# A change to a kernel

A Trainium2 kernel in raw Bass for eight cores. Each change is traced through the code before it is run; then its result is given, and at the end why.

## The inputs

The reference program's inputs, by name, type and shape, before any split over the cores:

~~~text
L0_attn_x: float32 [4, 1024, 256]
L0_attn_Wq: float32 [256, 256]
L0_attn_bq: float32 [256]
L0_attn_Wk: float32 [256, 256]
L0_attn_bk: float32 [256]
L0_attn_Wv: float32 [256, 256]
L0_attn_bv: float32 [256]
L0_attn_W1: float32 [256, 256]
L0_attn_b1: float32 [256]
L0_attn_W2: float32 [1024, 256]
L0_attn_b2: float32 [1024]
L0_attn_W3: float32 [256, 1024]
L0_attn_b3: float32 [256]
L0_ffn_Wq: float32 [256, 256]
L0_ffn_Wk: float32 [256, 256]
L0_ffn_Wv: float32 [256, 256]
L0_ffn_Wo: float32 [256, 256]
L0_ffn_g1: float32 [256]
L0_ffn_b1: float32 [256]
L0_ffn_g2: float32 [256]
L0_ffn_b2: float32 [256]
L0_ffn_Wg: float32 [256, 8]
L0_ffn_W1: float32 [8, 256, 128]
L0_ffn_W2: float32 [8, 128, 256]
~~~

## The kernel

This version passes the check below. Parts that the changes do not touch are left out, as marked.

~~~python
import math
from contextlib import ExitStack
import concourse.bass as bass
from concourse import mybir
ACT = mybir.ActivationFunctionType
ALU = mybir.AluOpType
AX = mybir.AxisListType
F32 = mybir.dt.float32
F32R = mybir.dt.float32r
BF16 = mybir.dt.bfloat16
U32 = mybir.dt.uint32
CORES = 8
P = 128
NB, S, D = 4, 1024, 256
HID = 1024
NH, DK = 16, 16
NE, EH = 8, 128
T = S // P
K = D // P
HALF = 512
C = S // HALF
TH = T // C
M2 = HID // P
LN_EPS = 1e-5
NORM_FLOOR = 1e-24
PARTS = 3
NPOS = 6
STACK = NPOS * DK
SHIFT_ROWS = 2
SLOTS = 4
VW = 32
QUARTER = HALF // 4
class LayerNorm:
    def __init__(self, sb, nc, name, mhalf, groups, once=None, twice=0):
        tiles, self.groups, self.mhalf = groups[-1].stop, groups, mhalf
        self.columns = [[0] * (g < (len(groups) if once is None else once)) + [1] * (g < twice)
                        for g in range(len(groups))]
        self.stats = sb(f"{name}_stats", [P, tiles, 6])
        self.mean_var = sb(f"{name}_mean_var", [P, tiles, 2])
        self.spread = sb(f"{name}_spread", [P, tiles, 2 if twice else 1])
        self.rstd = sb(f"{name}_rstd", [P, tiles, 2 if twice else 1])
        self.stats_done = nc.alloc_semaphore(f"{name}_stats_done")
        self.moments_done = nc.alloc_semaphore(f"{name}_moments_done")
        self.spread_done = nc.alloc_semaphore(f"{name}_spread_done")
        self.rstd_ready = nc.alloc_semaphore(f"{name}_rstd_ready")
    def tile_stats(self, dve, t, src):
        dve.bn_stats(self.stats[:, t, :], src).then_inc(self.stats_done, 1)
    def moments(self, dve, g):
        some = self.groups[g]
        dve.wait_ge(self.stats_done, some.stop)
        for t in some:
            dve.bn_aggr(self.mean_var[:, t, :], self.stats[:, t, :]).then_inc(self.moments_done, 1)
        dve.wait_ge(self.moments_done, some.stop)
        tiles = slice(some.start, some.stop)
        for u in self.columns[g]:
            scale, add = ((1.0, LN_EPS), (1.0 + LN_EPS, LN_EPS * LN_EPS))[u]
            dve.tensor_scalar(self.spread[:, tiles, u], self.mean_var[:, tiles, 1], scale, add, ALU.mult, ALU.add)\
                .then_inc(self.spread_done, 1)
    def roots(self, pool, g):
        some, columns = self.groups[g], self.columns[g]
        tiles, factors = slice(some.start, some.stop), slice(columns[0], columns[-1] + 1)
        pool.wait_ge(self.spread_done, sum(len(c) for c in self.columns[:g + 1]))
        pool.tensor_tensor(self.rstd[:, tiles, factors], self.spread[:, tiles, factors],
                           self.mhalf[:, 0:len(some) * len(columns)].rearrange("p (t u) -> p t u", u=len(columns)),
                           ALU.pow).then_inc(self.rstd_ready, 1)
    def wait_roots(self, eng, g):
        eng.wait_ge(self.rstd_ready, g + 1)
    def normalise(self, dve, t, dst, src, factor=0):
        return dve.tensor_scalar(dst, src, self.mean_var[:, t, 0:1], self.rstd[:, t, factor:factor + 1],
                                 ALU.subtract, ALU.mult)
def three_products(pe, out, w, m, first, last):
    pe.matmul(out, w[0], m[0], start=first, stop=False)
    pe.matmul(out, w[0], m[1], start=False, stop=False)
    return pe.matmul(out, w[1], m[0], start=False, stop=last)
def build(nc, a, out):
    with ExitStack() as ctx:
        def sb(name, shape, dt=F32):
            return ctx.enter_context(nc.sbuf_tensor(name, shape, dt))
        size = {F32: 4, F32R: 4, BF16: 2}
        def region(*layers):
            held, buffers = [], []
            for layer in layers:
                held.append(sum(math.prod(shape[1:]) * size[dt] for _, shape, dt in layer))
            for layer in layers[:-1]:
                with ExitStack() as layer_ctx:
                    buffers += [layer_ctx.enter_context(nc.sbuf_tensor(*buffer)) for buffer in layer]
            buffers += [sb(*buffer) for buffer in layers[-1]]
            if held[-1] < max(held):
                sb(f"{layers[-1][0][0]}_room", [P, (max(held) - held[-1]) // 4])
            return buffers
        def weight_pair(name, shape):
            hi = sb(f"{name}_hi", shape, F32R)
            lo, raw = region([(f"{name}_lo", shape, F32R)], [(f"{name}_raw", shape, F32)])
            return (hi, lo), raw
        def flat(buffer):
            return buffer[:, :, :].rearrange("p a b -> p (a b)")
        def semaphore(name):
            return nc.alloc_semaphore(name)
# ... lines 99 to 153 left out
        inv_sum = sb("inv_sum", [P, 2, TH])
        banks = ctx.enter_context(nc.psum_tensor("banks", [P, 8, HALF], F32))
        X, Y = 0, 4
# ... lines 157 to 171 left out
        q_dram = nc.dram_tensor("q_rows", [D, NPOS, HALF], BF16).ap()
        k_dram = nc.dram_tensor("k_rows", [D, NPOS, S], BF16).ap()
# ... lines 174 to 176 left out
        loaded = {n: semaphore(f"{n}_loaded") for n in weights if n != "WqkT"}
        wqk_loaded = [semaphore(f"wqk_loaded{k}") for k in range(K)]
        turn = {n: i for i, n in enumerate(loaded)}
        first_hi_cut, first_cut = semaphore("wqk_hi_cut"), semaphore("wqk_cut")
        hi_cut, later_cut = (semaphore(f"weights_{n}") for n in ("hi_cut", "later_cut"))
        def load_weights(eng, n):
            eng.dma_start(weights[n][2][:, :, :], a[n].rearrange("(k p) n -> p k n", p=P))\
                .then_inc(loaded[n], 16)
        def cut_weights_hi(act, n):
            hi, lo, raw = weights[n]
            act.wait_ge(loaded[n], 16)
            act.activation(hi[:, :, :], raw[:, :, :], ACT.Copy).then_inc(hi_cut, 1)
        def cut_weights_lo(eng, n):
            hi, lo, raw = weights[n]
            eng.wait_ge(hi_cut, turn[n] + 1)
            eng.tensor_tensor(lo[:, :, :], raw[:, :, :], hi[:, :, :].bitcast(F32), ALU.subtract)\
                .then_inc(later_cut, 1)
        def wait_weights(pe, n):
            pe.wait_ge(later_cut, turn[n] + 1)
        ident_zeroed, ident_ready = semaphore("ident_zeroed"), semaphore("ident_ready")
        consts, ones_set = semaphore("consts_loaded"), semaphore("v_ones_set")
        rows_loaded, rows_spread, rows_copied = (semaphore(f"bias_rows_{n}") for n in ("loaded", "spread", "copied"))
# ... lines 199 to 206 left out
        x_loaded = [semaphore(f"x_loaded{g}") for g in range(PAIRS)]
        x_normed = semaphore("x_normed")
        xT_ready, xT_hi, xT_lo = (semaphore(f"xT_{n}") for n in ("ready", "hi", "lo"))
        qk_ready, qk_biased = semaphore("qk_ready"), semaphore("qk_biased")
        squared, floored, rnorm_ready = semaphore("squared"), semaphore("floored"), semaphore("rnorm_ready")
        q_scaled = semaphore("q_scaled")
        v_ready, v_hi, v_lo = semaphore("v_ready"), semaphore("v_hi"), semaphore("v_lo")
        fold_ready, fold_hi, fold_lo = semaphore("fold_ready"), semaphore("fold_hi"), semaphore("fold_lo")
        w1_rows_loaded, moved = semaphore("w1_rows_loaded"), semaphore("b1_moved_steps")
        qkT_ready, qkT_hi, qkT_lo = (semaphore(f"qkT_{n}") for n in ("ready", "hi", "lo"))
        tile_ready, f32_done = semaphore("tile_ready"), semaphore("f32_done")
        hi_done, lo_done = semaphore("hi_done"), semaphore("lo_done")
        o_ready, den_inverted, o_done = semaphore("o_ready"), semaphore("den_inverted"), semaphore("o_done")
        h3_ready, h3_biased, h3_normed = semaphore("h3_ready"), semaphore("h3_biased"), semaphore("h3_normed")
        x1_done = semaphore("x1_done")
        prepared, rows_zeroed = semaphore("buffers_prepared"), semaphore("last_rows_zeroed")
        wo_last_loaded, last_ready = semaphore("wo_last_loaded"), semaphore("last_heads_ready")
        wo_added, last_added = semaphore("wo_added"), semaphore("last_heads_added")
        a_normed, z_done = semaphore("a_normed"), semaphore("z_done")
        part1_done, rest_done = semaphore("part1_done"), semaphore("rest_done")
        part2_done, part3_done = semaphore("part2_done"), semaphore("part3_done")
        unit_ready = semaphore("unit_ready")
        av_ready, av_copied, vh_ready = semaphore("av_ready"), semaphore("av_copied"), semaphore("vh_ready")
        q_loaded = [semaphore(f"q_loaded{n}") for n in range(SLOTS)]
        k_loaded = [semaphore(f"k_loaded{n}") for n in range(SLOTS)]
        shift_loaded = [semaphore(f"shift_loaded{n}") for n in range(SLOTS)]
        max_ready, max_read = semaphore("max_ready"), semaphore("max_read")
        neg_hi_done = semaphore("neg_hi_done")
        st_ready, exp_done, pv_done = semaphore("st_ready"), semaphore("exp_done"), semaphore("pv_done")
        o_copied = semaphore("o_copied")
        o_turned, inv_done, o_divided = semaphore("o_turned"), semaphore("inv_done"), semaphore("o_divided")
        aoT_ready = semaphore("aoT_ready")
        aoT_hi, aoT_lo = semaphore("aoT_hi"), semaphore("aoT_lo")
        wo_ready, m_normed = semaphore("wo_ready"), semaphore("m_normed")
        xfT_ready, xf_done, xf_hi, xf_lo = (semaphore(f"xf_{n}") for n in ("ready", "done", "hi", "lo"))
        gate_ready, choose, gap_exp_done = semaphore("gate_ready"), semaphore("choose"), semaphore("gap_exp_done")
        up_ready, up_hi, up_lo = semaphore("up_ready"), semaphore("up_hi"), semaphore("up_lo")
        down_ready, y_summed, y_normed = semaphore("down_ready"), semaphore("y_summed"), semaphore("y_normed")
        part_scaled, part_added = semaphore("part_scaled"), semaphore("part_added")
        out_done, out_stored = semaphore("out_done"), semaphore("out_stored")
        CUT_P = [0, T]
        CUT_H1 = [2 * T, 2 * T + K + M2]
        CUT_H2 = [2 * T + K, 2 * T + 2 * K + M2]
        CUT_A = 2 * (T + K + M2)
        def bank_of(n):
            if n < 2 * T:
                return X + n % 4
            for c in range(C):
                if CUT_H1[c] <= n < CUT_H1[c] + K:
                    return Y + n - CUT_H1[c]
            return Y + (n - CUT_H2[0]) % 4 if n < CUT_H1[1] else X + (n - CUT_H2[1]) % 4
        AX_BANK = (X, Y + 2)
        UNITS = ((1, 0, 0, 2), (1, 1, 0, 3), (0, 0, 0, 0), (0, 1, 0, 1), (1, 0, 1, 2), (1, 1, 1, 3))
        EARLY_UNITS = 4
        AV_BANK = (4, 5, 0, 1)
        unit_stored = [semaphore(f"unit_stored{n}") for n in range(len(UNITS))]
        def unit_parts(n):
            which, m, c, _ = UNITS[n]
            return (q_parts, k_parts)[which][:, PARTS * m:PARTS * m + PARTS, HALF * c:HALF * c + HALF]
        ST, PV, LAG = 4, 6, 3
        DIRECT = 2
        WO_BANK, LAST_BANK = 2, ((0, 1, 0, 1), (4, 5, 6, 3))
        GATE_BANK, UP_BANK, DOWN_BANK, FINAL_BANK = 6, (7, 0, 1), (2, 4), (7, 0, 1, 4)
        def last_out(n, t):
            column = D * (t // 2) if n == 0 else 0
            return banks[:, LAST_BANK[n][t], column:column + D]
        HEAD0 = 2 * TH + 1
        def step_base(j):
            return HEAD0 + (TH + 1) * j
        def transposed_step(j):
            return TH + 1 if j == 0 else step_base(j - 1) + (2 if j - 1 < NH - 2 else 1)
        xb = a["x"].rearrange("(t p) d -> p t d", p=P)
        outb = out.rearrange("(t p) d -> p t d", p=P)
        block = ctx.enter_context(nc.Block())
        @block.sync
        def _(sp):
            def store_unit(n):
                which, m, c, _ = UNITS[n]
                own = unit_parts(n)
                sources = ((own, own[:, 0:2, :], own[:, 0:1, :]) if which else
                           (own[:, 0:1, :].to_broadcast([P, 3, HALF]), own[:, 1:2, :].to_broadcast([P, 2, HALF]),
                            own[:, 2:3, :]))
                sp.wait_ge(part3_done, n + 1)
                for first, many, src in zip((0, 3, 5), (3, 2, 1), sources):
                    sp.dma_start((q_dram, k_dram)[which][P * m:P * m + P, first:first + many,
                                                         HALF * c:HALF * c + HALF], src).then_inc(unit_stored[n], 16)
            def load_stack(stack, rows, sems, j):
                sp.dma_start(stack[0:STACK, j % SLOTS, :], rows[DK * j:DK * j + DK, :, :]
                             .rearrange("r a s -> (r a) s")).then_inc(sems[j % SLOTS], 16)
            def load_shift(j):
                sp.wait_ge(max_read, transposed_step(j))
                for row, src in ((STACK, neg_hi), (STACK + 1, neg_lo)):
                    sp.dma_start(q_stack[row:row + 1, j % SLOTS, :].rearrange("o (t p) -> o t p", p=P),
                                 src[:, j % 2, :]).then_inc(shift_loaded[j % SLOTS], 16)
            def load_rows(g):
                two = slice(pairs[g].start, pairs[g].stop)
                sp.dma_start(x_in[:, two, :], xb[:, two, :]).then_inc(x_loaded[g], 16)
            load_rows(0)
# ... lines 305 to 356 left out
        def _(pool):
            pool.memset(mhalf[:, :], -0.5).then_inc(ident_zeroed, 1)
            pool.memset(ident[:, :], 0.0).then_inc(ident_zeroed, 1)
            pool.wait_ge(ident_zeroed, 2)
            pool.affine_select(out=ident[:, :], in_=ident[:, :], compare_op=ALU.not_equal, fill=1.0, base=0,
                               pattern=[[-1, P]], channel_multiplier=1).then_inc(ident_ready, 1)
            pool.memset(ones_line[:, :], 1.0).then_inc(ident_ready, 1)
# ... lines 364 to 371 left out
            for c in range(C):
                half = slice(TH * c, TH * c + TH)
                pool.wait_ge(floored, c + 1)
                pool.tensor_tensor(rnorm[:, half, :], ssq_floor[:, half, :],
# ... lines 376 to 391 left out
            def third_part(n):
                own = unit_parts(n)
                pool.wait_ge(part2_done, n + 1)
                pool.tensor_tensor(own[:, 2, :], rest32[:, n % 2, :], own[:, 1, :], ALU.subtract)\
                    .then_inc(part3_done, 1)
            for n in range(len(UNITS)):
                third_part(n)
            cut_weights_lo(pool, "Uo")
            def head_values(j):
                if j >= 2:
                    pool.wait_ge(pv_done, 4 * (j - 1))
                pool.tensor_copy(vh[:, j % 2, :, 0:DK], rows_v[:, :, DK * j:DK * j + DK]).then_inc(vh_ready, 1)
            pool.wait_ge(av_copied, T // 2)
            pool.wait_ge(prepared, 3)
            pool.memset(o_rows[:, :, D - DIRECT * DK:D], 0.0).then_inc(rows_zeroed, 1)
            for j in range(NH):
                head_values(j)
            for g in range(len(own_pairs)):
                ln_m.roots(pool, g)
            late = slice(TH // 2, TH)
            for e in range(NE - 1):
                pool.wait_ge(part_scaled, 2 * (e + 1))
                if e > 0:
                    pool.wait_ge(part_added, e)
                pool.tensor_tensor(y_rows[:, late, :], moe_part[:, e % 2, :, :], (y_rows if e else z)[:, late, :],
                                   ALU.add).then_inc(part_added, 1)
            for t in range(TH):
                ln_o.roots(pool, t)
        @block.scalar
        def _(act):
            def cut_hi(n, hi):
                act.wait_ge(f32_done, n + 1)
                act.activation(hi, f32[:, n % 2, :], ACT.Copy).then_inc(hi_done, 1)
            def make(n, bank, func, **kw):
                if n < CUT_A:
                    act.wait_ge(tile_ready, n + 1)
                if n >= 2:
                    act.wait_ge(lo_done, n - 1)
                act.activation(f32[:, n % 2, :], banks[:, bank, :], func, **kw).then_inc(f32_done, 1)
            def x_transposed_hi(c):
                for k in range(K):
                    act.wait_ge(xT_ready, K * c + k + 1)
                    act.activation(xT[0][:, k, HALF * c:HALF * c + HALF], banks[:, X + K * c + k, :], ACT.Copy)\
                        .then_inc(xT_hi, 1)
            def values_hi(n):
                act.wait_ge(v_ready, n + 1)
                act.activation(v[0][:, 2 * n:2 * n + 2, 0:D], banks[:, X + n, :].rearrange("p (u d) -> p u d", u=2),
                               ACT.Copy).then_inc(v_hi, 1)
            def qk_transposed_hi(tiles):
                for n in tiles:
                    which, c, k = 1 - n // (C * K), n // K % 2, n % K
                    act.wait_ge(qkT_ready, n + 1)
                    act.activation((qT, kT)[which][0][:, k, HALF * c:HALF * c + HALF], banks[:, Y + n % 4, :],
                                   ACT.Copy).then_inc(qkT_hi, 1)
            def scale_q(c):
                act.wait_ge(rnorm_ready, c + 1)
                for t in halves[c]:
                    act.activation(qk[:, t, 0:D], qk[:, t, 0:D], ACT.Copy, scale=rnorm[:, t, 0:1])\
                        .then_inc(q_scaled, 1)
            def probabilities(c, tiles):
                for kt in tiles:
                    n = CUT_P[c] + kt
                    make(n, bank_of(n), ACT.Exp, scale=rnorm[:, kt, 1:2])
                    cut_hi(n, wide[0][:, kt, :])
            def hidden_1(c):
                for m in range(K):
                    n = CUT_H1[c] + m
                    make(n, bank_of(n), ACT.Relu, bias=b1_moved[:, 1, m:m + 1])
                    cut_hi(n, h1T[0][:, m, :])
            def hidden_2(c):
                for m in range(M2):
                    n = CUT_H2[c] + m
                    make(n, bank_of(n), ACT.Relu, bias=b2_col[:, m:m + 1])
                    cut_hi(n, wide[0][:, m, :])
            act.dma_start(bias_line[:, :], a["bias_line"]).then_inc(rows_loaded, 16)
            act.wait_ge(rows_spread, 1)
            act.activation(bqk_row, banks[:, Y + 2, :], ACT.Copy).then_inc(rows_copied, 1)
            act.activation(bv_row, banks[:, Y + 3, 0:D], ACT.Copy).then_inc(rows_copied, 1)
            act.activation(b3_row[:, :], banks[:, Y + 3, D:2 * D], ACT.Copy).then_inc(rows_copied, 1)
            for k in range(K):
                act.wait_ge(wqk_loaded[k], 16)
                act.activation(wqk[0][:, k, :], wqk_raw[:, k, :], ACT.Copy).then_inc(first_hi_cut, 1)
            x_transposed_hi(0)
            cut_weights_hi(act, "Wv")
            cut_weights_hi(act, "W1T")
            x_transposed_hi(1)
            act.wait_ge(fold_ready, 1)
            act.activation(flat(wv[0]), banks[:, X, :], ACT.Copy).then_inc(fold_hi, 1)
            for t in range(T):
                act.wait_ge(qk_biased, t + 1)
# ... lines 482 to 508 left out
            def attention_input(c):
                for k in range(K):
                    n = CUT_A + K * c + k
                    act.wait_ge(tile_ready, n + 1)
                    make(n, AX_BANK[c] + k, ACT.Identity, bias=col["b1"][:, k:k + 1], scale=col["g1"][:, k:k + 1])
                    cut_hi(n, axT[0][:, k, HALF * c:HALF * c + HALF])
            def first_part(n):
                which, m, c, bank = UNITS[n]
                act.wait_ge(unit_ready, n + 1)
                act.activation(unit_parts(n)[:, 0, :], banks[:, bank, :], ACT.Copy,
                               scale=1.0 if which else DK ** -0.5).then_inc(part1_done, 1)
            def second_part(n):
                act.wait_ge(rest_done, n + 1)
                act.activation(unit_parts(n)[:, 1, :], rest32[:, n % 2, :], ACT.Copy).then_inc(part2_done, 1)
            def values_copied(n):
                act.wait_ge(av_ready, n + 1)
                act.activation(rows_v[:, 2 * n:2 * n + 2, :],
                               banks[:, AV_BANK[n], :].rearrange("p (u d) -> p u d", u=2), ACT.Copy)\
                    .then_inc(av_copied, 1)
            attention_input(0)
# ... lines 529 to 542 left out
            def exponential(j, kt):
                n = T * j + kt
                act.wait_ge(st_ready, n + 1)
                if j >= 2:
                    act.wait_ge(pv_done, 4 * (j - 2) + kt // 2 + 1)
                act.activation(probs[:, n % (2 * T), :], banks[:, ST + n % 2, :], ACT.Exp).then_inc(exp_done, 1)
            def copy_o(j):
                act.wait_ge(pv_done, 4 * (j + 1))
                if j >= 2:
                    act.wait_ge(o_turned, j - 1)
                act.activation(o_out[:, j % 2, :], banks[:, PV + j % 2, 0:QUARTER], ACT.Copy).then_inc(o_copied, 1)
            def attention_hi(k):
                act.wait_ge(aoT_ready, k + 1)
                act.activation(aoT[0][:, k, :], banks[:, k, :], ACT.Copy).then_inc(aoT_hi, 1)
            for j in range(NH):
                for kt in range(T):
                    exponential(j, kt)
                    if kt == LAG and j > 0:
                        copy_o(j - 1)
                    if (j, kt) in ((NH - 2, 4), (NH - 1, 1)):
                        attention_hi(j - (NH - 2))
            copy_o(NH - 1)
            for k in range(K):
                act.wait_ge(xfT_ready, k + 1)
                act.activation(xf32[:, k, :], banks[:, k, :], ACT.Identity, bias=col["b2"][:, k:k + 1],
                               scale=col["g2"][:, k:k + 1]).then_inc(xf_done, 1)
            for k in range(K):
                act.wait_ge(xf_done, k + 1)
                act.activation(xfT[0][:, k, :], xf32[:, k, :], ACT.Copy).then_inc(xf_hi, 1)
            def expert_hi(e):
                act.wait_ge(up_ready, e + 1)
                act.activation(hidden[0][:, e, :], banks[:, UP_BANK[e % 3], :], ACT.Relu).then_inc(up_hi, 1)
            def expert_scaled(e):
                act.wait_ge(down_ready, 2 * (e + 1))
                if e >= 2:
                    act.wait_ge(part_added, e - 1)
                for u in range(2):
                    act.activation(moe_part[:, e % 2, u, :], banks[:, DOWN_BANK[e % 2] + 1, D * u:D * u + D], ACT.Copy,
                                   scale=cw[:, 2 + u, e:e + 1]).then_inc(part_scaled, 1)
            act.wait_ge(choose, 6)
            act.activation(gap_exp[:, :], gap[:, :], ACT.Exp).then_inc(gap_exp_done, 1)
# ... lines 584 to 591 left out
        def _(dve):
            def cut_lo(n, hi, lo):
                dve.wait_ge(hi_done, n + 1)
                dve.tensor_tensor(lo, f32[:, n % 2, :], hi.bitcast(F32), ALU.subtract).then_inc(lo_done, 1)
            def cut_many(first, tiles, dst):
                for m in tiles:
                    cut_lo(first + m, dst[0][:, m, :], dst[1][:, m, :])
            def attention_rows(c):
                for t in halves[c]:
                    bank = banks[:, (Y, X)[c] + t % 4, :]
                    dve.wait_ge(o_ready, t + 1)
                    dve.reciprocal(rden[:, t:t + 1], bank[:, D:D + 1]).then_inc(den_inverted, 1)
                    dve.wait_ge(den_inverted, t + 1)
                    dve.tensor_scalar(tok[:, t, :], bank[:, 0:D], rden[:, t:t + 1], None, ALU.mult)\
                        .then_inc(o_done, 1)
            def values_lo(n):
                two = slice(2 * n, 2 * n + 2)
                dve.wait_ge(v_hi, n + 1)
                dve.tensor_tensor(v[1][:, two, 0:D], banks[:, X + n, :].rearrange("p (u d) -> p u d", u=2), v[0][:, two, 0:D].bitcast(F32),
                                  ALU.subtract).then_inc(v_lo, 1)
            def floor_norms(c):
                half = slice(TH * c, TH * c + TH)
                dve.wait_ge(squared, 2 * TH * (c + 1))
                dve.tensor_scalar(ssq_floor[:, half, :], ssq[:, half, :], NORM_FLOOR, None, ALU.max)\
                    .then_inc(floored, 1)
            def qk_transposed_lo(n):
                which, c, k = 1 - n // (C * K), n // K % 2, n % K
                half = slice(HALF * c, HALF * c + HALF)
                dst = (qT, kT)[which]
                dve.wait_ge(qkT_hi, n + 1)
                dve.tensor_tensor(dst[1][:, k, half], banks[:, Y + n % 4, :], dst[0][:, k, half].bitcast(F32),
                                  ALU.subtract).then_inc(qkT_lo, 1)
            def mlp_rows(c, tiles):
                for t in tiles:
                    dve.wait_ge(h3_ready, t + 1)
                    dve.tensor_tensor(tok[:, t, :], banks[:, (X, Y)[c] + t % 4, 0:D], b3_row[:, :], ALU.add)\
                        .then_inc(h3_biased, 1)
                    dve.wait_ge(h3_biased, t + 1)
                    ln_out.tile_stats(dve, t, tok[:, t, :])
            def first_residual(g):
                ln_out.wait_roots(dve, g)
                for t in pairs[g]:
                    ln_out.normalise(dve, t, tok[:, t, :], tok[:, t, :]).then_inc(h3_normed, 1)
                for t in pairs[g]:
                    dve.wait_ge(h3_normed, t + 1)
                    dve.tensor_tensor(tok[:, t, :], tok[:, t, :], x_in[:, t, :], ALU.add).then_inc(x1_done, 1)
                for t in pairs[g]:
                    dve.wait_ge(x1_done, t + 1)
                    ln_z.tile_stats(dve, t, tok[:, t, :])
                ln_z.moments(dve, g)
            def attention_input(g):
                ln_z.wait_roots(dve, g)
                for t in pairs[g]:
                    ln_z.normalise(dve, t, a_rows[:, t, :], tok[:, t, :], 1).then_inc(a_normed, 1)
            def attention_input_lo(c):
                for k in range(K):
                    half = slice(HALF * c, HALF * c + HALF)
                    cut_lo(CUT_A + K * c + k, axT[0][:, k, half], axT[1][:, k, half])
            def unit_rest(n):
                which, m, c, bank = UNITS[n]
                dve.wait_ge(part1_done, n + 1)
                if n >= 2:
                    dve.wait_ge(part3_done, n - 1)
                dve.scalar_tensor_tensor(out=rest32[:, n % 2, :], in0=banks[:, bank, :],
                                         scalar=1.0 if which else DK ** -0.5, in1=unit_parts(n)[:, 0, :],
                                         op0=ALU.mult, op1=ALU.subtract).then_inc(rest_done, 1)
            def input_moments(g):
                dve.wait_ge(x_loaded[g], 16)
                for t in pairs[g]:
                    ln_in.tile_stats(dve, t, x_in[:, t, :])
                ln_in.moments(dve, g)
            def input_rows(g):
                ln_in.wait_roots(dve, g)
                for t in pairs[g]:
                    ln_in.normalise(dve, t, xn[:, t, :], x_in[:, t, :]).then_inc(x_normed, 1)
            def x_transposed_lo(c):
                half = slice(HALF * c, HALF * c + HALF)
                for k in range(K):
                    dve.wait_ge(xT_hi, K * c + k + 1)
                    dve.tensor_tensor(xT[1][:, k, half], banks[:, X + K * c + k, :], xT[0][:, k, half].bitcast(F32),
                                      ALU.subtract).then_inc(xT_lo, 1)
# ... lines 673 to 689 left out
            for t in range(T):
                dve.wait_ge(qk_ready, t + 1)
                dve.tensor_tensor(qk[:, t, :], banks[:, Y + t % 4, :], bqk_row[:, :], ALU.add).then_inc(qk_biased, 1)
            floor_norms(0)
            floor_norms(1)
# ... lines 695 to 707 left out
            dve.wait_ge(consts, 16 * 2)
            dve.tensor_tensor(b1_moved[:, 1, :], b1_moved[:, 0, :], b1_col[:, :], ALU.add).then_inc(moved, 1)
            for n in range(2 * K, 3 * K):
                qk_transposed_lo(n)
# ... lines 712 to 753 left out
            def tile_maximum(j, q, step):
                dve.wait_ge(max_ready, step)
                dve.tensor_reduce(maxima[:, j % 2, q:q + 1], banks[:, 2 * ((step - 1) % 2):2 * ((step - 1) % 2) + 2, :],
                                  AX.XY, ALU.max).then_inc(max_read, 1)
            def negated_maxima(j):
                step = transposed_step(j)
                turned = banks[0:TH, 2 * ((step - 1) % 2), 0:P]
                dve.wait_ge(max_ready, step)
                if j >= 2:
                    dve.wait_ge(shift_loaded[(j - 2) % SLOTS], 32 * ((j - 2) // SLOTS + 1))
                dve.tensor_scalar(neg_hi[:, j % 2, :], turned, -1.0, None, ALU.mult).then_inc(neg_hi_done, 1)
                dve.wait_ge(neg_hi_done, j + 1)
                dve.scalar_tensor_tensor(out=neg_lo[:, j % 2, :], in0=turned, scalar=-1.0, in1=neg_hi[:, j % 2, :],
                                         op0=ALU.mult, op1=ALU.subtract).then_inc(max_read, 1)
            def divide_head(j):
                turned = banks[:, PV + j % 2, QUARTER:QUARTER + P].rearrange("p (u r) -> p u r", u=TH)
                dve.wait_ge(o_turned, j + 1)
                dve.reciprocal(inv_sum[:, j % 2, :], turned[:, :, DK]).then_inc(inv_done, 1)
                if j >= NH - DIRECT:
                    return
                dve.wait_ge(inv_done, j + 1)
                dve.tensor_tensor(o_rows[:, :, DK * j:DK * j + DK], turned[:, :, 0:DK],
                                  inv_sum[:, j % 2, :].unsqueeze(2).to_broadcast([P, TH, DK]), ALU.mult)\
                    .then_inc(o_divided, 1)
            def attention_lo(k):
                dve.wait_ge(aoT_hi, k + 1)
                dve.tensor_tensor(aoT[1][:, k, :], banks[:, k, :], aoT[0][:, k, :].bitcast(F32), ALU.subtract)\
                    .then_inc(aoT_lo, 1)
            def add_wo(k, two):
                rows = z[:, 2 * two:2 * two + 2, :]
                dve.wait_ge(wo_ready, 2 * k + two + 1)
                if k > 0:
                    dve.wait_ge(wo_added, two + 1)
                dve.tensor_tensor(rows, banks[:, WO_BANK + two, :].rearrange("p (t d) -> p t d", t=2), rows, ALU.add)\
                    .then_inc(wo_added, 1)
            for q in range(TH):
                tile_maximum(0, q, q + 1)
# ... lines 791 to 804 left out
                if more:
                    for q in range(1, TH - 1):
                        tile_maximum(j + 2, q, base + 2 + q)
                if j > 0:
                    divide_head(j - 1)
                if j == NH - 2:
                    dve.wait_ge(z_done, TH)
                    add_wo(0, 0)
                if more:
                    tile_maximum(j + 2, TH - 1, base + 1 + TH)
            def last_head_row(n, t):
                dve.wait_ge(inv_done, NH - DIRECT + n + 1)
                dve.wait_ge(last_ready, TH if n == 0 else TH + t + 1)
                dve.wait_ge(*((wo_added, K + t // 2 + 1), (last_added, t + 1))[n])
                dve.scalar_tensor_tensor(out=z[:, t, :], in0=last_out(n, t),
                                         scalar=inv_sum[:, n, t:t + 1], in1=z[:, t, :], op0=ALU.mult, op1=ALU.add)\
                    .then_inc(last_added, 1)
            add_wo(1, 1)
            for t in range(TH):
                last_head_row(0, t)
            divide_head(NH - 1)
            for g, some in enumerate(own_pairs):
                for t in some:
                    last_head_row(1, t)
                    dve.wait_ge(last_added, TH + t + 1)
                    ln_m.tile_stats(dve, t, z[:, t, :])
                ln_m.moments(dve, g)
            for g, some in enumerate(own_pairs):
                ln_m.wait_roots(dve, g)
                for t in some:
                    ln_m.normalise(dve, t, m_rows[:, t, :], z[:, t, :]).then_inc(m_normed, 1)
            for k in range(K):
                dve.wait_ge(xf_hi, k + 1)
                dve.tensor_tensor(xfT[1][:, k, :], xf32[:, k, :], xfT[0][:, k, :].bitcast(F32), ALU.subtract)\
                    .then_inc(xf_lo, 1)
            def after(step):
                dve.wait_ge(choose, step)
            def step(instruction):
                instruction.then_inc(choose, 1)
            def expert_lo(e):
                dve.wait_ge(up_hi, e + 1)
                dve.scalar_tensor_tensor(out=hidden[1][:, e, :], in0=banks[:, UP_BANK[e % 3], :], scalar=0.0,
                                         in1=hidden[0][:, e, :].bitcast(F32), op0=ALU.max, op1=ALU.subtract)\
                    .then_inc(up_lo, 1)
# ... lines 849 to 860 left out
            dve.wait_ge(gap_exp_done, 1)
            step(dve.tensor_scalar(gap_sum[:, :], gap_exp[:, :], 1.0, None, ALU.add))
            after(12)
            step(dve.reciprocal(share[:, :, 0], gap_sum[:, :]))
# ... lines 865 to 873 left out
            after(18)
            step(dve.tensor_tensor(cw[:, :, :], weighted[:, 0, :, :], weighted[:, 1, :, :], ALU.add))
            after(19)
            def expert_row(e, t, bank, column, ready):
                dve.wait_ge(down_ready, ready)
                if e > 0:
                    dve.wait_ge(y_summed, 2 * (e - 1) + min(t, 1) + 1)
                if t >= 2:
                    dve.wait_ge(part_added, e)
                dve.scalar_tensor_tensor(out=y_rows[:, t, :], in0=banks[:, bank, column:column + D],
                                         scalar=cw[:, t, e:e + 1], in1=(y_rows if e else z)[:, t, :],
                                         op0=ALU.mult, op1=ALU.add).then_inc(y_summed, 1)
            expert_lo(1)
            expert_lo(2)
# ... lines 888 to 892 left out
            def output_moments(t):
                expert_row(NE - 1, t, FINAL_BANK[t], 0, 2 * (NE - 1) + t + 1)
                dve.wait_ge(y_summed, 2 * (NE - 1) + t + 1)
                ln_o.tile_stats(dve, t, y_rows[:, t, :])
                ln_o.moments(dve, t)
            def output_rows(t):
                ln_o.wait_roots(dve, t)
                ln_o.normalise(dve, t, y_rows[:, t, :], y_rows[:, t, :]).then_inc(y_normed, 1)
                dve.wait_ge(y_normed, t + 1)
                dve.tensor_tensor(y_rows[:, t, :], y_rows[:, t, :], tok[:, t, :], ALU.add).then_inc(out_done, 1)
            for t in range(TH):
                output_moments(t)
# ... lines 905 to 908 left out
        def _(pe):
            def values(n):
                for u in range(2):
                    t = 2 * n + u
                    pe.wait_ge(fold_lo, 1)
                    for k in range(K):
                        mm = three_products(pe, banks[:, X + n, D * u:D * u + D],
                                            [w[:, k, P * t:P * t + P] for w in xT], [m[:, k, :] for m in wv],
                                            k == 0, k == K - 1)
                mm.then_inc(v_ready, 1)
# ... lines 919 to 931 left out
            def fold_values():
                wait_weights(pe, "Wv")
                wait_weights(pe, "W1T")
                for m in range(K):
                    for k in range(K):
                        mm = three_products(pe, banks[:, X, D * m:D * m + D], [w[:, k, P * m:P * m + P] for w in wv],
                                            [o[:, k, :] for o in w1], k == 0, k == K - 1)
                mm.then_inc(fold_ready, 1)
# ... lines 940 to 967 left out
            def transpose_o(c):
                pe.wait_ge(o_done, TH * (c + 1))
                for k in range(K):
                    if c == 1:
                        pe.wait_ge(f32_done, CUT_H2[0] + 4 + k + 1)
                    for q in range(TH):
                        mm = pe.transpose(banks[:, Y + k, P * q:P * q + P], tok[:, TH * c + q, P * k:P * k + P],
                                          ident[:, :])
                    mm.then_inc(tile_ready, 1)
# ... lines 977 to 1005 left out
            WARM = (14, 2, 3, 8)
            pe.wait_ge(ident_ready, 1)
            def transpose_x(c, many):
                for q in range(TH):
                    t = TH * c + q
                    if q == 2:
                        keep_warm(Y, many)
                    pe.wait_ge(x_normed, t + 1)
                    for k in range(K):
                        mm = pe.transpose(banks[:, X + K * c + k, P * q:P * q + P], xn[:, t, P * k:P * k + P], ident[:, :])
                        if q == TH - 1:
                            mm.then_inc(xT_ready, 1)
            def keep_warm(bank, many):
                for _ in range(many):
                    pe.transpose(banks[:, bank, 0:P], ident[:, :], ident[:, :])
# ... lines 1021 to 1063 left out
            FILL_ROWS, FILL_LOADS, FILL_MAXIMA, FILL_TAIL = (8, 3), 38, 3, (14, 3, 5)
            def fill(bank, many):
                for _ in range(many):
                    pe.matmul(banks[:, bank, :], uqk[0][:, 0, 0:P], uqk[0][:, 1, :], start=True, stop=True)
# ... lines 1068 to 1080 left out
            def project_unit(n):
                which, m, c, bank = UNITS[n]
                pe.wait_ge(lo_done, CUT_A + K * (c + 1))
                if n >= EARLY_UNITS:
                    pe.wait_ge(rest_done, n - EARLY_UNITS + 1)
                first = D * which + P * m
                for k in range(K):
                    mm = three_products(pe, banks[:, bank, :], [w[:, k, first:first + P] for w in uqk],
                                        [x[:, k, HALF * c:HALF * c + HALF] for x in axT], k == 0, k == K - 1)
                mm.then_inc(unit_ready, 1)
            def project_values(n):
                if AV_BANK[n] >= Y:
                    pe.wait_ge(h3_biased, TH + n + 1)
                else:
                    pe.wait_ge(rest_done, n + 1)
                for u in range(2):
                    t = 2 * n + u
                    for k in range(K):
                        mm = three_products(pe, banks[:, AV_BANK[n], D * u:D * u + D],
                                            [w[:, k, P * t:P * t + P] for w in axT], [m[:, k, :] for m in uv],
                                            k == 0, k == K - 1)
                mm.then_inc(av_ready, 1)
# ... lines 1103 to 1116 left out
            def max_tile(j, q, step):
# ... lines 1118 to 1121 left out
                if step <= 2:
                    pe.wait_ge((av_copied, rest_done)[step - 1], (T // 2, len(UNITS))[step - 1])
                else:
                    pe.wait_ge(max_read, step - 2)
                for c in range(C):
# ... lines 1127 to 1129 left out
            def transpose_maxima(j, need):
                step = transposed_step(j)
                pe.wait_ge(max_read, need)
                pe.transpose(banks[0:TH, 2 * ((step - 1) % 2), 0:P], maxima[:, j % 2, :], ident[:, :])\
                    .then_inc(max_ready, 1)
            def transposed_scores(j, kt):
                n, slot, rows = T * j + kt, j % SLOTS, STACK + SHIFT_ROWS
                if kt == 0:
                    pe.wait_ge(shift_loaded[slot], 32 * (j // SLOTS + 1))
                if n >= 2:
                    pe.wait_ge(exp_done, n - 1)
                pe.matmul(banks[:, ST + n % 2, :], k_stack[0:rows, slot, P * kt:P * kt + P], q_stack[0:rows, slot, :],
                          start=True, stop=True).then_inc(st_ready, 1)
            def weigh_values(j, kt):
                pe.wait_ge(exp_done, T * j + kt + 1)
                if kt == 0:
                    pe.wait_ge(vh_ready, j + 1)
                    if j >= 2:
                        pe.wait_ge(o_divided, j - 1)
                for u in range(4):
                    mm = pe.matmul(banks[VW * u:VW * u + VW, PV + j % 2, 0:QUARTER], vh[:, j % 2, kt, :],
                                   probs[:, (T * j + kt) % (2 * T), QUARTER * u:QUARTER * u + QUARTER],
                                   start=kt == 0, stop=kt == T - 1)
                if kt % 2 == 1:
                    mm.then_inc(pv_done, 1)
            def transpose_head(j):
                pe.wait_ge(o_copied, j + 1)
                pe.transpose(banks[:, PV + j % 2, QUARTER:QUARTER + P], o_out[:, j % 2, :], ident[:, :])\
                    .then_inc(o_turned, 1)
            def last_head(n):
                pe.wait_ge(wo_last_loaded, 16 * TH)
                for u in range(TH):
                    if n == 0 and u >= 2:
                        pe.wait_ge(last_ready, u - 1)
                    pe.matmul(last_out(n, u), o_out[VW * u:VW * u + DK, n, :], wo_last[VW * u:VW * u + DK, n, 0:D],
                              start=True, stop=True).then_inc(last_ready, 1)
            def wo_rows(k, two):
                pe.wait_ge(aoT_lo, k + 1)
                if k > 0:
                    pe.wait_ge(wo_added, two + 1)
                for t in (2 * two, 2 * two + 1):
                    mm = three_products(pe, banks[:, WO_BANK + two, D * (t % 2):D * (t % 2) + D],
                                        [w[:, k, P * t:P * t + P] for w in aoT], [m[:, k, :] for m in uo],
                                        True, True)
                mm.then_inc(wo_ready, 1)
            def transpose_o_rows(k):
                for u in range(TH):
                    mm = pe.transpose(banks[:, k, P * u:P * u + P], o_rows[:, u, P * k:P * k + P], ident[:, :])
                mm.then_inc(aoT_ready, 1)
            fill(PV + 1, FILL_LOADS)
            for q in range(TH):
                max_tile(0, q, q + 1)
                fill(PV + 1, FILL_MAXIMA)
            transpose_maxima(0, TH)
            for q in range(TH):
                max_tile(1, q, TH + 1 + q + 1)
                fill(PV + 1, FILL_MAXIMA)
            pe.wait_ge(prepared, 3)
            for j in range(NH):
                base, more = step_base(j), j + 2 < NH
                for kt in range(T):
                    transposed_scores(j, kt)
                    if more and kt == 0:
                        max_tile(j + 2, 0, base + 1)
                    if j + 1 < NH and kt == 1:
                        transpose_maxima(j + 1, base)
                    if more and kt >= 2 and kt % 2 == 0:
                        max_tile(j + 2, kt // 2, base + 2 + kt // 2)
                    if kt >= LAG and kt % 2 == 1:
                        weigh_values(j, kt - LAG)
                        weigh_values(j, kt - LAG + 1)
                    elif j > 0 and kt == 1:
                        weigh_values(j - 1, T - 2)
                        weigh_values(j - 1, T - 1)
                    if kt == T - 3 and j > 0:
                        transpose_head(j - 1)
                    if (j, kt) == (NH - 2, LAG):
# ... lines 1207 to 1215 left out
                    if (j, kt) == (NH - 1, 1):
                        wo_rows(0, 1)
                    if (j, kt) == (NH - 1, 4):
                        wo_rows(1, 0)
                    if (j, kt) == (NH - 1, 6):
                        wo_rows(1, 1)
                    if (j, kt) == (NH - 1, T - 1):
                        last_head(0)
            for kt in range(T - 2, T):
                weigh_values(NH - 1, kt)
            transpose_head(NH - 1)
            pe.wait_ge(exp_done, NH * T)
            pe.wait_ge(inv_done, NH - 1)
            pe.wait_ge(wo_added, 2 * K)
            last_head(1)
            fill(WO_BANK, FILL_TAIL[0])
            for q in range(TH):
                if q == 2:
                    fill(WO_BANK, FILL_TAIL[1])
                pe.wait_ge(m_normed, q + 1)
                for k in range(K):
                    mm = pe.transpose(banks[:, k, P * q:P * q + P], m_rows[:, q, P * k:P * k + P], ident[:, :])
                    if q == TH - 1:
                        mm.then_inc(xfT_ready, 1)
            fill(WO_BANK, FILL_TAIL[2])
            pe.wait_ge(xf_done, K)
            for t in range(TH):
                for k in range(K):
# ... lines 1244 to 1246 left out
            def expert_up(e):
                if e >= 3:
                    pe.wait_ge(up_lo, e - 2)
                for k in range(K):
                    mm = three_products(pe, banks[:, UP_BANK[e % 3], :], [w[:, k, EH * e:EH * e + EH] for w in u1],
                                        [m[:, k, :] for m in xfT], k == 0, k == K - 1)
                mm.then_inc(up_ready, 1)
            def expert_down(e):
                pe.wait_ge(up_lo, e + 1)
                if e >= 2:
                    pe.wait_ge(y_summed, 2 * (e - 1))
                    pe.wait_ge(part_scaled, 2 * (e - 1))
                for t in range(TH):
                    bank, column = ((DOWN_BANK[e % 2] + t // 2, D * (t % 2)), (FINAL_BANK[t], 0))[e == NE - 1]
                    mm = three_products(pe, banks[:, bank, column:column + D], [h[:, e, P * t:P * t + P] for h in hidden],
                                        [w[:, e, :] for w in u2], True, True)
                    if t % 2 == 1 or e == NE - 1:
                        mm.then_inc(down_ready, 1)
# ... lines 1265 to 1273 left out
def layout(inputs):
    import numpy as np
    a = {n.removeprefix("L0_attn_"): np.asarray(v) for n, v in inputs.items() if n.startswith("L0_attn_")}
    f = {n.removeprefix("L0_ffn_"): np.asarray(v) for n, v in inputs.items() if n.startswith("L0_ffn_")}
    arrays = {"WqkT": np.concatenate([a["Wq"].T, a["Wk"].T], axis=1)}
    arrays |= {f"W{n}T": a[f"W{n}"].T for n in "123"} | {n: a[n] for n in ("Wv", "W1")}
    arrays["bias_line"] = np.concatenate([a[n] for n in ("bq", "bk", "bv", "b3")]).reshape(1, -1)
    arrays |= {"Uqk": np.concatenate([f["Wq"], f["Wk"]], axis=1), "Uv": f["Wv"], "Uo": f["Wo"], "Ug": f["Wg"]}
    arrays |= {"U1": f["W1"].transpose(1, 0, 2).reshape(D, -1), "U2": f["W2"].reshape(-1, D)}
    arrays["columns"] = np.concatenate([v.reshape(-1, P).T for v in (a["b1"], a["b2"], f["g1"], f["b1"], f["g2"], f["b2"])],
                                       axis=1)
    return {n: np.ascontiguousarray(v) for n, v in arrays.items()}, a["x"]
def kernel(**inputs):
    import numpy as np
# ... lines 1288 to 1292 left out
    aps = {n: nc.dram_tensor(f"in_{n}", shape, F32, kind="ExternalInput").ap() for n, shape in shapes.items()}
    out = nc.dram_tensor("out", [HALF, D], F32, kind="ExternalOutput").ap()
    build(nc, aps, out)
    maps = []
    for core in range(CORES):
# ... lines 1298 to 1303 left out
~~~

## The check

Each version is built for the chip and then run in the instruction-level simulator with its race detector on. The run must end, and the outputs must be finite and agree with the reference within bounds. A version can fail by a data race, a semaphore race, a deadlock, NaN or inf, wrong values, a read of memory that it has not written, or a refusal by the build. The simulator fills memory that was never written with NaN and refuses most reads of bytes that still belong to an earlier tile. The race detector takes semaphore waits and drains, with what follows from them, as order. Queue order serves between TensorE's matmuls and transposes, except in the row-tile case below; on another engine it does not order a compute instruction's write after an earlier compute instruction's read, whatever the distance. It also counts as data races, when nothing orders them, two engines on one PSUM bank and 32-partition quadrant, reads included; two matmuls from different row tiles of one tiling mode into one bank and quadrant; and two Pool instructions in which different Q7 cores both read or both write the same 16 partitions, the cores being counted from each operand's start partition. A wait on an engine's compute instruction covers its earlier compute instructions. Most reads of SBUF or PSUM bytes last written under another tensor's name are refused, padding included.

## Change 1, to the kernel above

~~~diff
--- before.py
+++ after.py
@@ -222,6 +222,7 @@
         prepared, rows_zeroed = semaphore("buffers_prepared"), semaphore("last_rows_zeroed")
         wo_last_loaded, last_ready = semaphore("wo_last_loaded"), semaphore("last_heads_ready")
         wo_added, last_added = semaphore("wo_added"), semaphore("last_heads_added")
+        last_scaled, last_part_added = semaphore("last_head_scaled"), semaphore("last_head_part_added")
         a_normed, z_done = semaphore("a_normed"), semaphore("z_done")
         part1_done, rest_done = semaphore("part1_done"), semaphore("rest_done")
         part2_done, part3_done = semaphore("part2_done"), semaphore("part3_done")
@@ -265,11 +266,10 @@
             return (q_parts, k_parts)[which][:, PARTS * m:PARTS * m + PARTS, HALF * c:HALF * c + HALF]
         ST, PV, LAG = 4, 6, 3
         DIRECT = 2
-        WO_BANK, LAST_BANK = 2, ((0, 1, 0, 1), (4, 5, 6, 3))
+        WO_BANK, LAST_BANK = 2, ((0, 1, 2, 6), (4, 5, 3, 0))
         GATE_BANK, UP_BANK, DOWN_BANK, FINAL_BANK = 6, (7, 0, 1), (2, 4), (7, 0, 1, 4)
         def last_out(n, t):
-            column = D * (t // 2) if n == 0 else 0
-            return banks[:, LAST_BANK[n][t], column:column + D]
+            return banks[:, LAST_BANK[n][t], 0:D]
         HEAD0 = 2 * TH + 1
         def step_base(j):
             return HEAD0 + (TH + 1) * j
@@ -406,9 +406,12 @@
             pool.memset(o_rows[:, :, D - DIRECT * DK:D], 0.0).then_inc(rows_zeroed, 1)
             for j in range(NH):
                 head_values(j)
+            late = slice(TH // 2, TH)
+            pool.wait_ge(last_scaled, 2)
+            pool.wait_ge(last_added, TH)
+            pool.tensor_tensor(z[:, late, :], moe_part[:, 0, :, :], z[:, late, :], ALU.add).then_inc(last_part_added, 1)
             for g in range(len(own_pairs)):
                 ln_m.roots(pool, g)
-            late = slice(TH // 2, TH)
             for e in range(NE - 1):
                 pool.wait_ge(part_scaled, 2 * (e + 1))
                 if e > 0:
@@ -562,6 +565,11 @@
                     if (j, kt) in ((NH - 2, 4), (NH - 1, 1)):
                         attention_hi(j - (NH - 2))
             copy_o(NH - 1)
+            act.wait_ge(inv_done, NH)
+            for t in (2, 3):
+                act.wait_ge(last_ready, TH + t + 1)
+                act.activation(moe_part[:, 0, t - 2, :], last_out(1, t), ACT.Copy, scale=inv_sum[:, 1, t:t + 1])\
+                    .then_inc(last_scaled, 1)
             for k in range(K):
                 act.wait_ge(xfT_ready, k + 1)
                 act.activation(xf32[:, k, :], banks[:, k, :], ACT.Identity, bias=col["b2"][:, k:k + 1],
@@ -814,7 +822,7 @@
                     tile_maximum(j + 2, TH - 1, base + 1 + TH)
             def last_head_row(n, t):
                 dve.wait_ge(inv_done, NH - DIRECT + n + 1)
-                dve.wait_ge(last_ready, TH if n == 0 else TH + t + 1)
+                dve.wait_ge(last_ready, TH * n + t + 1)
                 dve.wait_ge(*((wo_added, K + t // 2 + 1), (last_added, t + 1))[n])
                 dve.scalar_tensor_tensor(out=z[:, t, :], in0=last_out(n, t),
                                          scalar=inv_sum[:, n, t:t + 1], in1=z[:, t, :], op0=ALU.mult, op1=ALU.add)\
@@ -825,8 +833,11 @@
             divide_head(NH - 1)
             for g, some in enumerate(own_pairs):
                 for t in some:
-                    last_head_row(1, t)
-                    dve.wait_ge(last_added, TH + t + 1)
+                    if t < 2:
+                        last_head_row(1, t)
+                        dve.wait_ge(last_added, TH + t + 1)
+                    else:
+                        dve.wait_ge(last_part_added, 1)
                     ln_m.tile_stats(dve, t, z[:, t, :])
                 ln_m.moments(dve, g)
             for g, some in enumerate(own_pairs):
@@ -1158,9 +1169,10 @@
                     .then_inc(o_turned, 1)
             def last_head(n):
                 pe.wait_ge(wo_last_loaded, 16 * TH)
+                if n == 0:
+                    pe.wait_ge(wo_added, K + 1)
+                    pe.wait_ge(inv_done, NH - 1)
                 for u in range(TH):
-                    if n == 0 and u >= 2:
-                        pe.wait_ge(last_ready, u - 1)
                     pe.matmul(last_out(n, u), o_out[VW * u:VW * u + DK, n, :], wo_last[VW * u:VW * u + DK, n, 0:D],
                               start=True, stop=True).then_inc(last_ready, 1)
             def wo_rows(k, two):
@@ -1225,10 +1237,11 @@
                 weigh_values(NH - 1, kt)
             transpose_head(NH - 1)
             pe.wait_ge(exp_done, NH * T)
-            pe.wait_ge(inv_done, NH - 1)
             pe.wait_ge(wo_added, 2 * K)
+            pe.wait_ge(last_added, 1)
             last_head(1)
-            fill(WO_BANK, FILL_TAIL[0])
+            pe.wait_ge(last_added, 2)
+            fill(LAST_BANK[0][1], FILL_TAIL[0])
             for q in range(TH):
                 if q == 2:
                     fill(WO_BANK, FILL_TAIL[1])
~~~

### Trace

1. Hunks, in order.
 - Two new semaphores, `last_scaled` and `last_part_added`.
 - `LAST_BANK` becomes `((0, 1, 2, 6), (4, 5, 3, 0))`, and `last_out` always uses columns 0:256.
 - Pool: `late` moves up. A new add of `moe_part[:, 0]` into `z[:, 2:4]` comes before `ln_m.roots`.
 - ACT: after `copy_o(15)`, two scaled copies of banks 3 and 0 into `moe_part[:, 0, 0..1]`.
 - DVE: the head-14 wait becomes `last_ready >= t + 1`. Head-15 rows 2 and 3 are replaced by a wait on `last_part_added`.
 - PE: `last_head(0)` waits on `wo_added` 3 and `inv_done` 15 and loses its `last_ready` waits. Before `last_head(1)`, `inv_done` 15 gives way to `last_added` 1. The first tail fill goes to bank 1 after `last_added` 2.

2. Do the four matmuls of `last_head(0)` share a bank across row tiles? `o_out[VW * u:VW * u + DK...]` starts at partitions 0, 32, 64 and 96, so there are four row tiles, each writing all 128 output partitions. The old banks 0,1,0,1 needed `last_ready, u - 1`. The new banks 0,1,2,6 are distinct, so the removed wait guarded nothing that remains.

3. Are those banks free at (15, 7)?
 - Banks 0 and 1 last held `transpose_o_rows`, read by `attention_hi` and `attention_lo`. `wo_rows(0, ·)` and `wo_rows(1, ·)` already waited on `aoT_lo` 1 and 2 on PE.
 - Bank 2 was written by `wo_rows(1, 0)` and read by `add_wo(1, 0)`, the third `wo_added`. `wait_ge(wo_added, K + 1)` is 3, the same count that `last_head_row(0, 0)` uses for z rows 0 and 1.
 - Bank 6 is `PV + 14 % 2`. Its readers are `copy_o(14)`, which precedes `transpose_head(14)`, and `reciprocal` in `divide_head(14)`, which increments `inv_done` to 15. Head 14 >= `NH - DIRECT` returns there, so nothing reads bank 6 afterwards. Head 15 uses bank 7.

4. Can these new PE waits deadlock?
 - `inv_done` 15 needs `o_turned` 15. `transpose_head(14)` is issued at kt = 5, before kt = 7. It needs `copy_o(14)`, on ACT at (15, 3), which needs `pv_done` 60 from `weigh_values(14, 7)`, on PE at (15, 1).
 - `wo_added` 3 needs `wo_ready` 3, issued at kt = 4. The `add_wo(1, 0)` call is in left-out lines. The only printed DVE calls are `add_wo(0, 0)` in the loop and `add_wo(1, 1)` after it, so its exact place is not seen. The old DVE code already met that count before `last_head_row(0, 0)`, and `add_wo(1, 1)` waits for only `wo_added` 2.
 - The remaining possibility is a DVE instruction that needs `last_head(0)` ahead of the third `wo_added`. Its only printed consumers are the `last_head_row` calls after `add_wo(1, 1)`. No cycle appears.

5. Are the partial waits on `last_ready` sound? `last_head_row(0, t)` waits for 1, 2, 3, 4 while four row tiles run together. The Trainium skill's TensorE page says matmuls complete in program order, so count t + 1 means u = t has finished. Head 15 then yields 5 to 8, all from the same queue.

6. `last_head(1)` uses banks 4, 5, 3, 0.
 - Banks 4 and 5 are free after `exp_done` 128, and bank 3 after `wo_added` 4.
 - Bank 0 holds row tile 0 of `last_head(0)`, and the new writer is row tile 96. PE queue order would not suffice here. `pe.wait_ge(last_added, 1)` waits for `last_head_row(0, 0)`, which itself waited for `last_ready` 1 and read bank 0. Both the reader and the earlier matmul are ordered.
 - The dropped `inv_done` wait now stands earlier on PE, inside `last_head(0)`, and bank 6 is no longer written here.

7. Fill in bank 1: its reader is `last_head_row(0, 1)`, closed by `last_added` 2. Could DVE be held short of 2? Rows 0 and 1 need only `inv_done` 15, `last_ready` 1 and 2, and `wo_added` 3, all of which precede. The later fills go to bank 2, read by row (0, 2). They come after `m_normed` 2, which covers earlier DVE instructions. The transposes into banks 0 and 1 start after `m_normed` 1.

8. Does ACT still read bank 0 when the transposes start? ACT reads `last_out(1, 3)`, bank 0. DVE runs both groups of stats before any `normalise`, and t = 2 waits on `last_part_added` 1. Pool increments that after `last_scaled` 2. Thus `m_normed` 1 follows both ACT reads. DVE meanwhile touches banks 2, 6, 7, 4, 5 and ACT touches 3, 0. The one DVE use of bank 0, row (0, 0), ended before PE issued the matmul that ACT waits for. There is no ACT/DVE bank overlap.

9. ACT operands: `scale=inv_sum[:, 1, t:t + 1]` is a [P,1] scalar. Its writer is `divide_head(15)` with 15 % 2 = 1, and `act.wait_ge(inv_done, NH)` is 16, exactly that reciprocal. `last_ready` 7 and 8 name u = 2 and 3. Input is PSUM fp32 [128, 256] and output is SBUF, which is legal for ScalarE.

10. Tail cycle check. ACT waits for `inv_done` 16. DVE reaches `divide_head(15)` after the four head-14 rows and needs `o_turned` 16. PE's `transpose_head(15)` needs `o_copied` 16, and `copy_o(15)` precedes the new ACT waits. `last_head(1)` needs all the exponentials, already issued. Pool needs `last_scaled` 2 and `last_added` 4. DVE blocks on `last_part_added` without yet needing `ln_m.roots`; `wait_roots` is in the second loop. It drains.

11. z by tile. Rows (0, 0..3) give `last_added` 1 to 4, rows (1, 0..1) give 5 and 6, and the DVE waits `TH + t + 1` are 5 and 6. Pool waits for 4, so z tiles 2 and 3 carry head 14. It adds head 15's scaled part from shape [P, 2, 256], matching `z[:, 2:4, :]`. DVE writes only tiles 0 and 1 meanwhile. Nothing printed waits for `last_added` 7 or 8. The sum is the same product plus z, so values agree.

12. Reuse of `moe_part[:, 0]`. `expert_scaled(0)` has no `part_added` wait, so does its write race with the new Pool read? It waits on `down_ready` 2, which follows `up_lo` from DVE, and DVE had passed `last_part_added` 1. That orders the Pool read and the old ACT write. Pool's e = 0 read of z waits on `part_scaled` 2 through the same chain, so the Pool write-then-read has semaphore order. All Pool operands here start at partition 0, so the Q7 cores match.

13. Where does `moe_part` live? Its declaration is left out. If it shares bytes with a buffer still live during head 15, the earlier ACT write would clash. The printed lines do not show this, so it stays an unseen risk. The two semaphores are a small growth.

14. Weighing: no printed line leads to a fault. The riskiest new access is `last_head(1)` writing bank 0 from row tile 96 after row tile 0 and a DVE read, closed by `pe.wait_ge(last_added, 1)`. Close behind is the ACT read of bank 0 before the transposes, closed by `dve.wait_ge(last_part_added, 1)`. The residual doubt is the placement of `moe_part`. The forecast is that the version passes.

Verdict before the run: it passes the check (chance of passing: 85 in 100).

### Result

The version passed the check. It also gave the right result on a Trainium2 chip.

## Why change 1 passed

A near version failed with a data race:

~~~text
PsumBankConflict: PSUM bank conflict (core 0): PE WRITE(banks) and the earlier DVE READ(banks) both use PSUM bank 2, partitions 0-31, and nothing orders them: the earlier instruction is DVE instruction #334 and engine PE is only synchronized with DVE instructions through #332.
[cut]
~~~

From that version to this one:

~~~diff
--- before.py
+++ after.py
@@ -1241,5 +1241,6 @@
             pe.wait_ge(last_added, 1)
             last_head(1)
-            fill(WO_BANK, FILL_TAIL[0])
+            pe.wait_ge(last_added, 2)
+            fill(LAST_BANK[0][1], FILL_TAIL[0])
             for q in range(TH):
                 if q == 2:
~~~

The easiest place to break is the end of the TensorE stream, where warm-up fills write a bank that VectorE may still be reading. Head 14's results now lie in banks 0, 1, 2 and 6. Before `last_head(1)`, TensorE's furthest wait on VectorE is `pe.wait_ge(last_added, 1)`, which covers the read of bank 0 by `last_head_row(0, 0)` and no later VectorE instruction.

The near version then issued `fill(WO_BANK, FILL_TAIL[0])`, and `WO_BANK` is 2. `last_out(0, 2)` is also bank 2, read by `last_head_row(0, 2)`. The message reports a PE write against DVE read #334 in bank 2, with PE synchronized only through #332. Likely #332 is row (0, 0) and #334 is row (0, 2).

This version fills `LAST_BANK[0][1]`, bank 1, whose last reader is row (0, 1), and `pe.wait_ge(last_added, 2)` covers it. The later fills of bank 2 follow the wait for `m_normed` 2, which covers all head-14 rows. In the kernel before the change, head 14 used only banks 0 and 1, and `wo_added` 4 covered VectorE's last read of bank 2.

The deciding rule is in the PSUM skill page and the message: two engines on one bank and quadrant need order, reads included.

The trace in hindsight. The forecast was right. Step 7 decided it, by pairing the fill of bank 1 with `last_added` 2 and the later fills with `m_normed` 2.

Step 8 is false at "DVE meanwhile touches banks 2, 6, 7, 4, 5". ScalarE first waits for `inv_done` 16, which covers the head-14 rows and the read of bank 7, so only banks 4 and 5 remain for VectorE. The conclusion of no overlap stands.

Step 4 rested on the left-out place of `add_wo(1, 0)`, and step 13 on the left-out declaration of `moe_part`. The pass shows no deadlock and no reported clash from either in the simulator. The separate chip run gave the right result.

To carry over. When results move to other PSUM banks, recheck every dummy fill that names a bank, and match the semaphore count before it to the last reader of that exact bank.
